# Transformer layer: low-rank GELU feed-forward, causal attention, feed-forward again

A Trainium2 kernel in raw Bass for eight cores, and a series of changes to it. Each change is traced through the code, then its result is given.

The kernel keeps the fp32 residual `x` in SBUF as four chunks of 512 tokens and runs a low-rank feed-forward, causal attention over eight head pairs, and the feed-forward again, with a layer norm before each. Five instruction queues (`PE`, `ACT`, `DVE`, `POOL`, `SP`) are recorded in program order: `do` queues a compute instruction with one semaphore increment and returns a token, and `need` turns tokens into waits. DMAs count by 16 on the semaphores of `Landing`. `stream` walks 32 slots per chunk and runs the side work that `put` placed at each slot, while attention steps pull projections and norms from generators such as `bridge` and `window`. Most users of the eight PSUM banks pass them on through `bank_free`.

## The inputs

The reference program's inputs, by name, type and shape, before any split over the cores:

~~~text
L0_attn_x: float32 [8, 2048, 1024]
L0_attn_Q_w: float32 [16, 1024, 64]
L0_attn_Q_b: float32 [16, 64]
L0_attn_K_w: float32 [16, 1024, 64]
L0_attn_K_b: float32 [16, 64]
L0_attn_V_w: float32 [16, 1024, 64]
L0_attn_V_b: float32 [16, 64]
L0_attn_O_w: float32 [16, 64, 1024]
L0_attn_O_b: float32 [1024]
L0_ffn_U1: float32 [1024, 256]
L0_ffn_V1: float32 [256, 4096]
L0_ffn_b1: float32 [4096]
L0_ffn_U2: float32 [4096, 256]
L0_ffn_V2: float32 [256, 1024]
L0_ffn_b2: float32 [1024]
~~~

## The kernel

This version passes the check below. Parts that the changes do not touch are left out, as marked.

~~~python
import itertools
import numpy as np
import ml_dtypes
import concourse.bass as bass
import concourse.mybir as mybir
from concourse.bass_utils import run_bass_kernel_spmd
F32 = mybir.dt.float32
BF16 = mybir.dt.bfloat16
AF = mybir.ActivationFunctionType
OP = mybir.AluOpType
AX = mybir.AxisListType
S = 2048
D = 1024
NM = D // 128
NP = 8
RK = 256
DF = 4096
NF = DF // 128
TC = 512
NCH = S // TC
EPS = 1e-5
KB = 1024
C_B1, C_B2, C_QB, C_KB, C_OB, NCOL = 0, 32, 40, 48, 56, 64
class Queue:
    def __init__(self, nc, name):
        self.sem = nc.alloc_semaphore("q_" + name)
# ... lines 27 to 30 left out
    def need(self, *tokens):
        for t in tokens:
            if t is None:
                continue
            if isinstance(t, list):
                self.need(*t)
                continue
            sem, val = t
            if self.passed.get(id(sem), 0) >= val:
                continue
            self.passed[id(sem)] = val
            self.items.append(lambda e, sem=sem, val=val: e.wait_ge(sem, val))
    def do(self, fn):
        self.n += 1
        self.items.append(lambda e, fn=fn: fn(e).then_inc(self.sem, 1))
        return (self.sem, self.n)
    def run(self, fn):
        self.items.append(fn)
    def drained(self):
        return (self.sem, self.n)
    def play(self, e):
        for f in self.items:
            f(e)
class Landing:
    def __init__(self, nc, name):
        self.sem = nc.alloc_semaphore("d_" + name)
        self.n = 0
    def load(self, q, out, src):
        self.n += 16
        q.items.append(lambda e, out=out, src=src: e.dma_start(out, src).then_inc(self.sem, 16))
        return (self.sem, self.n)
def build_nc(debug=()):
    nc = bass.Bass("TRN2", target_bir_lowering=False, dynamic_dma_scratch_size=2048)
    def dram(name, shape, dt=F32, kind="ExternalInput"):
        return nc.dram_tensor(name, shape, dt, kind=kind).ap()
# ... lines 66 to 86 left out
    PE, ACT, DVE, POOL, SP = (Queue(nc, n) for n in ("pe", "act", "dve", "pool", "sp"))
# ... lines 88 to 93 left out
    def at(name, shape, dt, off):
        return nc.alloc_sbuf_tensor_at(name, [128] + shape, dt, offset=off)
    R_X, R_YB, R_AT = region(64 * KB), region(32 * KB), region(32 * KB)
    R_V, R_QK, R_PT, R_W = region(24 * KB), region(24 * KB), region(8 * KB), region(16 * KB)
    R_SQ, R_RS, R_VAR = region(8 * KB), region(4 * KB), region(4 * KB)
    R_C = region(5 * KB)
# ... lines 100 to 126 left out
    ps = nc.alloc_psum_tensor("ps", [128, 8, 512], F32)
# ... lines 128 to 132 left out
    def load_x(c, i):
        t_x[c][i] = ld_x[c][i].load(SP, x[:, c, 2 * i:2 * i + 2, :], d_x[c, :, 2 * i:2 * i + 2, :])
    t_eps = POOL.do(lambda e: e.memset(epsc, EPS))
    def ln_cast(c, i, xb, x_ready, free=None, q=DVE):
        q.need(x_ready, free)
        return q.do(lambda e: e.tensor_copy(xb[:, 2 * i:2 * i + 2, :], x[:, c, 2 * i:2 * i + 2, :]))
    def ln_square(q, i, src, ready, free, buf):
        o, a = buf[:, 2 * i:2 * i + 2, :], src[:, 2 * i:2 * i + 2, :]
        q.need(ready, free)
        if q is ACT:
            return q.do(lambda e: e.activation(o, a, AF.Square))
        return q.do(lambda e: e.tensor_tensor(o, a, a, OP.mult))
# ... lines 145 to 155 left out
    def ln_var(slot, b1, t1, b2, t2, free):
        return ln_var2(slot, b2, t2, ln_var1(slot, b1, t1, free))
# ... lines 158 to 187 left out
    def u1_chunk(F, c, banks, xb, ready):
        return [u1_half(F, c, m, banks[m], xb, ready) for m in range(2)]
# ... lines 190 to 227 left out
    def ffn_v2(F, c, m, b):
        PE.need(F["t_qm"][c], F["t_v2"], bank_free[b])
        PE.run(lambda e: e.matmul(ps[:, b, :], F["v2"][:, 0, 128 * m:128 * (m + 1)], F["qm"][:, c % 2, 0, :],
                                  start=True, stop=False))
        t = PE.do(lambda e: e.matmul(ps[:, b, :], F["v2"][:, 1, 128 * m:128 * (m + 1)], F["qm"][:, c % 2, 1, :],
                                     start=False, stop=True))
        if m == NM - 1:
            F["qm_free"][c % 2] = t
        DVE.need(t, F["t_b2"], F["t_xin"][c, m])
        t = DVE.do(lambda e: e.scalar_tensor_tensor(
            x[:, c, m, :], ps[:, b, :], F["b2"][:, m:m + 1], x[:, c, m, :], OP.add, OP.add))
        bank_free[b] = t
        return t
    def new_ffn(**kw):
        F = dict(t_pb={}, t_gelu={}, t_u2={}, t_qm={}, pb_free=[None, None], qm_free=[None, None],
# ... lines 243 to 249 left out
    NST = 6
# ... lines 251 to 286 left out
    def load_v2():
        for r in range(2):
            w_in["v2", r] = stage(d_v2[r])
    def center_v2():
        F1["t_v2"], F1["t_v2r"] = [], []
        for r in range(2):
# ... lines 293 to 304 left out
            t = DVE.do(lambda e, r=r: e.tensor_copy(rmb[:, r, :], rmc[:, r:r + 1].broadcast_to([128, 128])))
            F1["t_v2"].append(t)
    def center_b2():
        DVE.need(t_b2h)
# ... lines 309 to 314 left out
        DVE.need(t)
        F1["t_b2"] = DVE.do(lambda e: e.tensor_scalar(b2c, b2h, mb2, None, OP.subtract))
    u1_cast = []
    for i in range(2):
# ... lines 319 to 333 left out
    DVE.need(t_cs)
    F1["t_u1"] = []
    for i in range(2):
        t = DVE.do(lambda e, i=i: e.tensor_tensor(
            u1b[:, 4 * i:4 * i + 4, :], stg[:, u1_st[i][0], :].rearrange("p (c r) -> p c r", c=4),
            ps[:, 0:1, 0:RK].broadcast_to([128, 4, RK]), OP.subtract))
        F1["t_u1"].append(t)
        st_free[u1_st[i][0]] = t
    bank_free[0] = t
    cast0 += [ln_cast(0, i, xb0, t_x[0][i]) for i in range(1, 4)]
    sq0 = [ln_square(ACT, i, xb0, cast0[i], None, sq) for i in range(4)]
    def pair_mm(b, lhs, tiles, i, ready):
        PE.need(ready)
# ... lines 347 to 355 left out
    for i in range(4):
        t1 = pair_mm(5, lambda k: ones, xb0, i, cast0[i])
        if i == 3:
            t2 = pair_mm(6, lambda k: ones, sq, i, sq0[i])
        for m in range(2):
            tk[m] = pair_mm((7, 3)[m], lambda k, m=m: u1b[:, k, 128 * m:128 * (m + 1)], xb0, i, F1["t_u1"])
        if i < 3:
            pair_mm(6, lambda k: ones, sq, i, sq0[i])
    sq_free = t2
    t_r = ln_rstd(0, 1, ln_var(0, 5, t1, 6, t2, None))
    t_mu = {}
    ld_mu = [Landing(nc, f"mu{i}") for i in range(NCH)]
    def keep_mean(c, b, tok):
        DVE.need(tok, st_free[5] if c >= 2 else None)
        t_mu[c] = DVE.do(lambda e: e.tensor_copy(mu[c], ps[:, b, :]))
        bank_free[b] = [bank_free[b], t_mu[c]]
    L = {"sqf": sq_free, ("c", 0): cast0}
    keep_mean(0, 5, t1)
# ... lines 374 to 376 left out
    cast_v1u2(0)
    u1_evict(F1, 0, (7, 3), tk, t_r)
    load_v1u2(3)
    for i in range(2):
        load_x(1, i)
    DVE.need(t_cols)
    t_b2h = DVE.do(lambda e: e.tensor_scalar(b2h, cols[:, C_B2:C_B2 + 8], 0.5, None, OP.mult))
    t_yb = [None] * NCH
    sq1 = at("sq1", [NM, TC], BF16, R_W + 8 * KB)
    def ln1_prep(c, i):
        t = ln_cast(c, i, yb[:, c], t_x[c][i])
        L.setdefault(("c", c), []).append(t)
        L.setdefault(("s", c), []).append(ln_square(DVE, i, yb[:, c], t, L.get("sq1f"), sq1))
    def ln1_stat(c, b1, b2):
        a = ln_sum(b1, yb[:, c], L["c", c])
        b = ln_sum(b2, sq1, L["s", c])
        L["sq1f"] = b
        L["v", c] = ln_var(0, b1, a, b2, b, F1["rstd0_free"])
        keep_mean(c, b1, a)
    def x_center(c, m):
        DVE.need(t_mu[c], L["c", c][m // 2])
        F1["t_xin"][c, m] = DVE.do(lambda e: e.tensor_tensor(
            x[:, c, m, :], x[:, c, m, :], mu[c], OP.subtract))
    def mean_out(c, b):
        PE.need(F1["t_qm"][c], F1["t_v2"], bank_free[b])
        PE.run(lambda e: e.matmul(ps[:, b, :], rmb[:, 0, :], qm[:, c % 2, 0, :], start=True, stop=False))
        t = PE.do(lambda e: e.matmul(ps[:, b, :], rmb[:, 1, :], qm[:, c % 2, 1, :], start=False, stop=True))
        F1["qm_free"][c % 2] = t
        DVE.need(t, F1["t_b2"], [F1["t_xin"][c, m] for m in range(NM)])
        t = DVE.do(lambda e: e.scalar_tensor_tensor(
            mu[c][0:1], ps[0:1, b, :], mb2[0:1, :], mu[c][0:1], OP.add, OP.add))
        bank_free[b] = t
        SP.need(t)
        L["mud", c] = ld_mu[c].load(SP, s_mu[c:c + 1, :], mu[c][0:1])
    def ln2_tile(c, m, b):
        t = ffn_v2(F1, c, m, b)
        if m % 2:
            def square():
                L.setdefault(("s2", c), []).append(ln_square(ACT, m // 2, x[:, c], t, L["sqf"], sq))
            if c == NCH - 1:
                soon(1500, square)
            else:
                square()
    def ln2_stat(c, b):
        L["sqf"] = t = ln_sum(b, sq, L["s2", c])
        DVE.need(t, L.get("rstd1_free"))
        bank_free[b] = L["v2", c] = DVE.do(lambda e: e.tensor_copy(var[:, 1, :], ps[:, b, :]))
    def ln2_scale(c, m, q=DVE, slot=1):
        q.need(L["r2", c], L["u1", c])
        t = q.do(lambda e: e.tensor_tensor(yb[:, c, m, :], x[:, c, m, :], rstd[:, slot, :], OP.mult))
        L.setdefault(("y", c), []).append(t)
        if m == NM - 1:
            t_yb[c] = L["y", c]
            if slot == 1:
                L["rstd1_free"] = L["y", c]
    def f1_break(c, banks):
        lo = 0 if c + 1 < NCH else 1
        hi = 2 if c >= 1 else 1
        t = ln_rstd(lo, hi, [L.get(("v", c + 1)), L.get(("v2", c - 1))])
        if c >= 1:
            L["r2", c - 1] = t
        if c + 1 < NCH:
            tk = u1_chunk(F1, c + 1, banks, yb[:, c + 1], None)
            L["u1", c + 1] = tk
            u1_evict(F1, c + 1, banks, tk, t)
    L["u1", 0] = tk
    extra = {}
    def put(c, s, fn, *args):
        extra.setdefault(NF * c + s, []).append(lambda: fn(*args))
    for j in range(1, 8):
        put(0, 4 * j - 3, cast_v1u2, j)
# ... lines 448 to 450 left out
    put(0, 5, load_x, 1, 3)
    put(0, 9, load_v1u2, 6)
    put(0, 13, load_v1u2, 7)
    put(0, 17, load_v2)
    for i in range(4):
        put(0, 18 + i, load_x, 2, i)
        put(1, 5 + i, load_x, 3, i)
    for i, s in enumerate((18, 20, 23, 26)):
        put(0, s, ln1_prep, 1, i)
    put(0, 28, ln1_stat, 1, 5, 6)
    put(0, 29, f1_break, 0, (7, 5))
    put(0, 3, center_b2)
    put(0, 31, center_v2)
    for m in range(NM):
        put(0, 4 + 3 * m, x_center, 0, m)
        for c in range(1, NCH):
            put(c, (0, 1, 2, 5, 8, 11, 20, 21)[m], x_center, c, m)
    for c in range(1, NCH):
        for m in range(8):
            put(c, 3 + (3 * m) // 2, ln2_tile, c - 1, m, (7, 5, 6)[m % 3])
        put(c, 15, mean_out, c - 1, 6)
        put(c, 17, ln2_stat, c - 1, 7)
        if c + 1 < NCH:
            for i in range(4):
                put(c, 14 + i, ln1_prep, c + 1, i)
            put(c, 20, ln1_stat, c + 1, 6, 7)
        put(c, 23, f1_break, c, (5, 6))
        for m in range(8):
            put(c, 26 + (3 * m) // 4, ln2_scale, c - 1, m)
    def stream(F, chunks, head=()):
        n = chunks * NF
        for g in range(n + 2):
            if g < n:
                ffn_v1(F, g)
            for fn in extra.pop(g, []):
                fn()
            if g >= 2:
                u = g - 2
                if u % NF == 1:
                    ffn_u2(F, u - 1)
                if u % NF:
                    ffn_u2(F, u)
        assert not extra, extra.keys()
    ld_sc = [Landing(nc, f"sc{i}") for i in range(4)]
    t_sc = []
    def keep_weights():
        SP.need(F1["t_v1"], F1["t_u2w"], F1["t_u1"], F1["t_v2r"])
        t_sc.extend([ld_sc[0].load(SP, s_v1, v1b[:, :, :, :]), ld_sc[1].load(SP, s_u2, u2b[:, :, :]),
                     ld_sc[2].load(SP, s_u1, u1b[:, :, :]), ld_sc[3].load(SP, s_v2, v2r[:, :, :])])
    put(1, 9, keep_weights)
    V = [at(f"V{i}", [16, 2, 192], BF16, R_V + 12 * KB * i) for i in range(2)]
    QZ = [at(f"QZ{i}", [2, S], BF16, R_QK + 12 * KB * i) for i in range(2)]
    KM = [at(f"KM{i}", [S], BF16, R_QK + 12 * KB * i + 8 * KB) for i in range(2)]
# ... lines 504 to 509 left out
    LR = [at("LR0", [TC], F32, R_RS + 2 * KB), at("LR1", [TC], F32, R_VAR + 2 * KB)]
# ... lines 511 to 516 left out
    t_V = {}
    t_QK = {}
    qk_free = [None, None]
    t_nb = {}
# ... lines 521 to 523 left out
    ab_n = [0]
    now = [0.0]
    agenda = []
    def soon(ns, fn):
        agenda.append((now[0] + ns, fn))
    def run_due(upto=None):
        t = now[0] if upto is None else upto
        for a in [a for a in agenda if a[0] <= t]:
            agenda.remove(a)
            a[1]()
    def main_bank():
        ab_n[0] += 1
        return 6 + ab_n[0] % 2
    def side_bank():
        return 6 + (ab_n[0] + 1) % 2
    def w_load(i, src, free=None):
        SP.need(w_stage_free[i], free)
        return ld_w[i].load(SP, wst[:, i], src)
    def w_cast(i, t_ld, dst, free):
        POOL.need(t_ld, free)
        w_stage_free[i] = POOL.do(lambda e: e.tensor_copy(dst, wst[:, i]))
        return w_stage_free[i]
    def qk_proj(p, which, ch, q=DVE, b=None):
        s = (p + 1) % 2
        b = main_bank() if b is None else b
        PE.need(t_w["qk"[which], p], t_yb[ch], bank_free[b])
        t = None
        for k in range(NM):
            f = lambda e, k=k: e.matmul(ps[:, b, :], wqk[:, which, k, :], yb[:, ch, k, :],
                                        start=(k == 0), stop=(k == NM - 1))
            if k < NM - 1:
                PE.run(f)
                yield 1
            else:
                t = PE.do(f)
        if ch == NCH - 1:
            wq_free[which] = t
        if p == 0:
            n = nsqb_n[0] % 3
            nsqb_n[0] += 1
        else:
            n = 4 * which + ch
        nsq, nfree = (nsq_b, nsqb_free) if p == 0 else (nsq_a, nsq_free)
        csl = slice(TC * ch, TC * (ch + 1))
        q.need(t, qk_free[s], t_cols)
        if p == 0 and which == 1:
            q.need(L["mud", 0 if ch < 2 else 1])
        toks = []
        if which == 0:
            for h in range(2):
                r = slice(64 * h, 64 * h + 64)
                toks.append(DVE.do(lambda e, r=r, h=h: e.tensor_scalar(
                    QZ[s][r, h, csl], ps[r, b, :], cols[r, C_QB + p:C_QB + p + 1], None, OP.add)))
        elif q is ACT:
            toks.append(ACT.do(lambda e: e.activation(
                KM[s][:, csl], ps[:, b, :], AF.Identity, bias=cols[:, C_KB + p:C_KB + p + 1])))
        else:
            toks.append(DVE.do(lambda e: e.tensor_scalar(
                KM[s][:, csl], ps[:, b, :], cols[:, C_KB + p:C_KB + p + 1], None, OP.add)))
        bank_free[b] = toks[-1]
        t_QK.setdefault(p, []).extend(toks)
        t_QK[p, which, ch] = toks
        def squares():
            DVE.need(toks, nfree[n] if p or nfree[n] else st_free[3])
            if which == 0:
                for h in range(2):
                    r = slice(64 * h, 64 * h + 64)
                    tn = DVE.do(lambda e, r=r, h=h: e.tensor_tensor(
                        nsq[r, n, :], QZ[s][r, h, csl], QZ[s][r, h, csl], OP.mult))
            else:
                tn = DVE.do(lambda e: e.tensor_tensor(nsq[:, n, :], KM[s][:, csl], KM[s][:, csl], OP.mult))
            L["n", p, which, ch] = (n, tn)
        if p == 0:
            squares()
        else:
            soon(1300, squares)
        yield 1
    def norm(p, which, ch, b=None):
        n, tn = L["n", p, which, ch]
        nsq, nfree = (nsq_b, nsqb_free) if p == 0 else (nsq_a, nsq_free)
        b = side_bank() if b is None else b
        PE.need(tn, bank_free[b])
        t = PE.do(lambda e: e.matmul(ps[:, b, :], blk2, nsq[:, n, :], start=True, stop=True))
        nfree[n] = t
        DVE.need(t)
        j = 4 * which + ch
        t = DVE.do(lambda e: e.tensor_reduce(nmax[:, j:j + 1], ps[:, b, :], AX.X, OP.max))
        bank_free[b] = t
        L["m", p] = t
        yield 1
    def bound(p):
        DVE.need(L["m", p])
        t = DVE.do(lambda e: e.tensor_reduce(ucol[:, 0:2], nmax.rearrange("p (a b) -> p a b", a=2), AX.X, OP.max))
        DVE.need(t)
        t = DVE.do(lambda e: e.scalar_tensor_tensor(ucol[:, 2:3], ucol[:, 0:1], 1e-12, ucol[:, 1:2],
                                                    OP.max, OP.mult))
        DVE.need(t)
        t = DVE.do(lambda e: e.tensor_scalar(ucol[:, 2:3], ucol[:, 2:3], 1e-30, None, OP.max))
        L["b", p] = t
    def bound_root(p):
        ACT.need(L["b", p])
        t = ACT.do(lambda e: e.activation(ucol[:, 3:4], ucol[:, 2:3], AF.Ln))
        ACT.need(t)
        L["u", p] = ACT.do(lambda e: e.activation(ucol[:, 3:4], ucol[:, 3:4], AF.Exp, scale=0.5))
    def bound_out(p):
        b = side_bank()
        PE.need(L["u", p], bank_free[b], t_cf)
        for h in range(2):
            f = lambda e, h=h: e.matmul(ps[:, b, h:h + 1], sel[:, h, :], ucol[:, 3:4], start=True, stop=True)
            if h == 0:
                PE.run(f)
            else:
                t = PE.do(f)
        DVE.need(t, L.get(("qkend", p - 2)))
        t = DVE.do(lambda e: e.tensor_copy(nbias[:, 2 * (p % 2):2 * (p % 2) + 2], ps[:, b, 0:2]))
        bank_free[b] = t
        t_nb[p] = t
        yield 1
    def bound0(cs):
        for c in cs:
            kc = km0[:, c:c + 1]
            DVE.need(L["m", 0])
            if c == 0:
                t = DVE.do(lambda e, kc=kc: e.tensor_copy(kc, nmax[:, 4:5]))
            else:
                t = DVE.do(lambda e, c=c, kc=kc: e.tensor_tensor(kc, km0[:, c - 1:c], nmax[:, 4 + c:5 + c], OP.max))
            DVE.need(t)
            t = DVE.do(lambda e, c=c, kc=kc: e.scalar_tensor_tensor(
                uc0[:, c:c + 1], nmax[:, c:c + 1], 1e-12, kc, OP.max, OP.mult))
        DVE.need(t)
        v = uc0[:, cs[0]:cs[-1] + 1]
        L["b0", cs[0]] = DVE.do(lambda e: e.tensor_scalar(v, v, 1e-30, None, OP.max))
    def bound0_root(cs):
        v = uc0[:, cs[0]:cs[-1] + 1]
        ACT.need(L["b0", cs[0]])
        t = ACT.do(lambda e: e.activation(v, v, AF.Ln))
        ACT.need(t)
        L["u0", cs[0]] = ACT.do(lambda e: e.activation(v, v, AF.Exp, scale=0.5))
    def bound0_out(cs):
        b, n = side_bank(), len(cs)
        v = uc0[:, cs[0]:cs[-1] + 1]
        PE.need(L["u0", cs[0]], bank_free[b], t_cf)
        for h in range(2):
            f = lambda e, h=h: e.matmul(ps[:, b, n * h:n * h + n], sel[:, h, :], v, start=True, stop=True)
            if h == 0:
                PE.run(f)
            else:
                t = PE.do(f)
        DVE.need(t)
        t = DVE.do(lambda e: e.tensor_copy(
            nb0.rearrange("p (h c) -> p h c", h=2)[:, :, cs[0]:cs[-1] + 1],
            ps[:, b, 0:2 * n].rearrange("p (h c) -> p h c", h=2)))
        bank_free[b] = t
        for c in cs:
            t_nb0[c] = t
        yield 1
    t_nb0 = {}
    def v_proj(gr, kt0, b=None):
        b = main_bank() if b is None else b
        PE.need(t_w["v", gr], t_yb[kt0 // 4], bank_free[b])
        for kt in (kt0, kt0 + 1):
            o = 256 * (kt - kt0)
            for k in range(NM):
                f = lambda e, k=k, kt=kt, o=o: e.matmul(
                    ps[:, b, o:o + 256], yb[:, kt // 4, k, 128 * (kt % 4):128 * (kt % 4 + 1)],
                    wvb[:, k, :], start=(k == 0), stop=(k == NM - 1))
                if k < NM - 1:
                    PE.run(f)
                    if k % 2:
                        yield 1
                else:
                    t = PE.do(f)
                    if kt == kt0:
                        yield 1
        DVE.need(t, vslot_free[gr % 2], t_vb[0])
        dst = V[gr % 2][:, kt0:kt0 + 2, :, :].rearrange("p t a (h d) -> p (t a) h d", h=3)[:, :, 0:3:2, :]
        td = DVE.do(lambda e: e.tensor_tensor(
            dst, ps[:, b, :].rearrange("p (a h d) -> p a h d", a=4, h=2),
            vbr[:, :].rearrange("p (a h d) -> p a h d", a=4, h=2), OP.add))
        t_V[gr, kt0] = t_V[gr, kt0 + 1] = td
        bank_free[b] = td
        if kt0 == 14:
            wv_free[0] = t
        yield 1
    def norm_mid(p, main, which):
        u = 0
        for _ in main:
            yield 1
            u += 1
            if u == 4:
                for w, ch in which:
                    yield from norm(p, w, ch)
    def go(gen):
        for _ in gen:
            pass
    def wqk_load(p, which):
        L["wl", p, which] = w_load(which, (d_wq if which == 0 else d_wk)[p])
    def wqk_cast(p, which):
        t_w["qk"[which], p] = w_cast(which, L["wl", p, which], wqk[:, which], wq_free[which])
    def wv_load(gr, j):
        L["vl", gr, j] = w_load(j, d_wv[2 * gr + j])
    def wv_cast(gr, j):
        t_w.setdefault(("v", gr), []).append(
            w_cast(j, L["vl", gr, j], wvb[:, :, 128 * j:128 * (j + 1)], wv_free[0]))
    t_vb = [None]
    def vb_load(gr):
        SP.need(L.get(("vbuse", gr - 1)))
        ld_vb.load(SP, vbr[:, 0:256], d_vb[0:1, 256 * gr:256 * (gr + 1)].partition_broadcast(128))
        t_vb[0] = ld_vb.load(SP, vbr[:, 256:512], d_vb[0:1, 256 * gr:256 * (gr + 1)].partition_broadcast(128))
    t_one, t_z = [], []
    def v_ones(i):
        POOL.need(st_free, L.get(("v1f", i)))
        t_one.append(POOL.do(lambda e: e.memset(V[i][:, :, :, 64:128], 1.0)))
    def q_zeros(i):
        for h in range(2):
            r = slice(64 - 64 * h, 128 - 64 * h)
            POOL.need(POOL.drained())
            t_z.append(POOL.do(lambda e, h=h, r=r: e.memset(QZ[i][r, h, :], 0.0)))
        POOL.need(POOL.drained())
    first = [(d_wq, 0, wqk[:, 0]), (d_wk, 0, wqk[:, 1]), (d_wv, 0, wvb[:, :, 0:128]), (d_wv, 1, wvb[:, :, 128:256])]
    t_first = {}
    def first_load(n):
        i = n % 3
        SP.need(st_free[i])
        t_first[n] = ld_st[i].load(SP, stg[:, i, :], first[n][0][first[n][1]].rearrange("p a f -> p (a f)"))
    def first_cast(n):
        i = n % 3
        POOL.need(t_first[n], t_sc)
        dst = first[n][2]
        st_free[i] = POOL.do(lambda e: e.tensor_copy(dst, stg[:, i, :].rearrange("p (a f) -> p a f", a=NM)))
        if n < 2:
            t_w["qk"[n], 0] = st_free[i]
        else:
            t_w.setdefault(("v", 0), []).append(st_free[i])
    def first_stage():
        w_stage_free[0] = w_stage_free[1] = L["sq1f"]
# ... lines 760 to 764 left out
    put(1, 12, vb_load, 0)
    put(1, 12, lambda: t_cf.append(ld_cf.load(SP, sel[:, :, :], d_cf)))
    for n in range(4):
        put(2, n, first_cast, n)
        if n == 0:
            put(2, 0, first_load, 3)
    put(2, 4, v_ones, 0)
    put(2, 5, q_zeros, 1)
    put(2, 22, first_stage)
    put(2, 18, lambda: go(qk_proj(0, 0, 0, b=5)))
    put(2, 25, lambda: go(qk_proj(0, 1, 0, b=7)))
    put(2, 27, lambda: go(norm(0, 0, 0, 5)))
    put(2, 28, lambda: go(norm(0, 1, 0, 6)))
    put(2, 29, lambda: go(v_proj(0, 0, 7)))
    put(2, 31, lambda: go(v_proj(0, 2, 5)))
    put(3, 16, lambda: go(qk_proj(0, 0, 1, b=5)))
    put(3, 19, lambda: go(qk_proj(0, 1, 1, b=6)))
    put(3, 21, lambda: go(norm(0, 0, 1, 7)))
    put(3, 23, lambda: go(v_proj(0, 4, 5)))
    put(3, 24, lambda: go(norm(0, 1, 1, 6)))
    put(3, 27, bound0, (0, 1))
    put(3, 31, bound0_root, (0, 1))
    vslot_free = [t_one, t_one]
    stream(F1, NCH)
    POOL.need(F1["t_u2"][127], F1["t_gelu"][127])
    q_zeros(0)
    for b in range(3):
        bank_free[b] = [F1["t_gelu"][g] for g in range(125, 128) if g % 3 == b]
    def bridge():
        yield from v_proj(0, 6)
        for m in range(NM):
            if m == 1:
                yield from bound0_out((0, 1))
            ln2_tile(3, m, main_bank())
            yield 1
            yield 1
        mean_out(3, main_bank())
        L["v1f", 1] = [F1["qm_free"][1], L["mud", 2], L["mud", 3]]
        qk_free[0] = [t_z[2:], F1["qm_free"][1]]
        yield 1
        yield 1
        yield from qk_proj(0, 0, 2)
        if len(L["s2", 3]) < 4:
            run_due(1e12)
        b = main_bank()
        L["sqf"] = t = ln_sum(b, sq, L["s2", 3])
        def root():
            ACT.need(t, t_eps, F1["rstd0_free"])
            bank_free[b] = tl = ACT.do(lambda e: e.activation(var[:, 0, :], ps[:, b, :], AF.Ln, bias=epsc))
            ACT.need(tl)
            L["r2", 3] = ACT.do(lambda e: e.activation(rstd[:, 0, :], var[:, 0, :], AF.Exp, scale=-0.5))
            for m in range(NM):
                soon(1500 + 700 * m, lambda m=m: ln2_scale(3, m, DVE, 0))
        for m in range(NM):
            yield 1
        soon(400, root)
        yield from qk_proj(0, 1, 2, ACT)
        yield from norm_mid(0, v_proj(0, 8), [(0, 2)])
        yield from norm_mid(0, v_proj(0, 10), [(1, 2)])
        bound0((2,))
        soon(1500, lambda: bound0_root((2,)))
        while t_yb[3] is None:
            run_due(agenda[0][0])
        yield from qk_proj(0, 0, 3)
        wqk_cast(1, 0)
        if ("u0", 2) not in L:
            run_due(1e12)
        yield from bound0_out((2,))
        yield from qk_proj(0, 1, 3, ACT)
        wqk_cast(1, 1)
        yield from norm_mid(0, v_proj(0, 12), [(0, 3)])
        yield from norm_mid(0, v_proj(0, 14), [(1, 3)])
        bound0((3,))
        soon(1500, lambda: bound0_root((3,)))
        L["vbuse", 0] = t_V[0, 15]
        L["v1f", 1].append(nsqb_free)
        v_ones(1)
    ORDER = [(0, 0), (1, 0), (0, 1), (1, 1), (2, 0), (2, 1), (3, 0), (3, 1)]
    ORDER7 = [(0, 0), (0, 1), (1, 0), (1, 1), (2, 0), (2, 1), (3, 0), (3, 1)]
# ... lines 844 to 847 left out
            for r in range(n):
                steps.append((p, c, h, r, n, 8 * p + it))
    t_s, t_e, t_av = {}, {}, {}
    LR_free = [L["rstd1_free"], L["rstd1_free"]]
    later = {}
    t_at = {}
    LAG = 3
    def tile_cols(c, kt):
        return max(0, 128 * (kt - 4 * c))
    def qk_step(i):
        p, c, h, r, n, it = steps[i]
        s = (p + 1) % 2
        lo = 256 if r == n - 1 else 0
        sl = i % 2
        if p == 0:
            PE.need(t_z[:2], t_QK[0, 0, c], [t_QK[0, 1, j] for j in range(c + 1)])
        PE.need(t_e.get(i - 2), t_QK[p] if p else None)
        if i < 2:
            PE.need(bank_free[2 * sl], bank_free[2 * sl + 1])
        t = None
        for j in range(2):
            kt = 2 * r + j
            f = lambda e, j=j, kt=kt: e.matmul(
                ps[:, 2 * sl + j, lo:TC], KM[s][:, 128 * kt:128 * (kt + 1)],
                QZ[s][:, h, TC * c + lo:TC * (c + 1)], start=True, stop=True)
            if j == 0:
                PE.run(f)
            else:
                t = PE.do(f)
        now[0] += 218 if r == n - 1 else 431
        t_s[i] = t
        ACT.need(t, t_av.get(i - 4), t_nb[p] if p else t_nb0[c])
# ... lines 880 to 886 left out
        if r >= n - 2:
            f = 0 if r == n - 2 else 2
            v = pt[:, i % 4, :, :].rearrange("p a (b t) -> p (a b) t", t=128)[:, f:f + 6:5, :]
            POOL.need(t_e[i])
            L["pt", i] = POOL.do(lambda e, v=v: e.tensor_tensor(v, v, mask, OP.mult))
        if r == n - 1 and (i + 1 == len(steps) or steps[i + 1][0] != p):
            L["qkend", p] = t_e[i]
            qk_free[s] = t
    def av_step(i):
# ... lines 896 to 898 left out
        if r == 0:
            PE.need(bank_free[b])
        PE.need(L["pt", i], [t_V[gr, 2 * r + j] for j in range(2)], t_one)
        t = None
        for j in range(2):
# ... lines 904 to 910 left out
            else:
                t = PE.do(f)
        now[0] += 218 if r == n - 1 else 380 if r == n - 2 else 431
        t_av[i] = t
        if r < n - 1:
# ... lines 916 to 930 left out
        if i + 1 < len(steps) and steps[i + 1][4] == 2:
            invert()
            later.setdefault(i + LAG + 1, []).append(multiply)
        else:
            later.setdefault(i + LAG + 1, []).append(invert)
            later.setdefault(i + LAG + 2, []).append(multiply)
        if i + 1 == len(steps) or steps[i + 1][0] != p:
            if p % 2:
                vslot_free[gr % 2] = [t]
    def bound0_last():
        if ("u0", 3) not in L:
            run_due(1e12)
        yield from bound0_out((3,))
    def window(p):
        gr = p // 2 + 1
        new = p % 2 == 0 and gr < 4
        more = p + 2 < NP
        mains = [(lambda w=w, ch=ch: qk_proj(p + 1, w, ch)) for w in range(2) for ch in range(4)]
        if gr < 4:
            mains += [(lambda kt=kt: v_proj(gr, kt)) for kt in range(8 * (p % 2), 8 * (p % 2) + 8, 2)]
        after = {}
        if new:
# ... lines 953 to 961 left out
            after[8] = lambda: wqk_load(p + 2, 1)
            after[10] = lambda: wqk_cast(p + 2, 1)
        if p == 0:
            yield from bridge()
        if -1 in after:
            after[-1]()
        pend, square_at, bank_at, root_at = list(range(8)), {}, 0.0, None
        def one_norm(n):
            nonlocal root_at, bank_at
            if ("n", p + 1, n // 4, n % 4) not in L:
                run_due(1e12)
            yield from norm(p + 1, n // 4, n % 4)
            bank_at = now[0] + 1300
            if n == 7:
                bound(p + 1)
                root_at = now[0] + 2700
        def small(n, u):
            nonlocal root_at
            if pend and now[0] >= max(bank_at, square_at.get(pend[0], 1e12)) and (u <= 5 or n >= 9):
                yield from one_norm(pend.pop(0))
            elif root_at is not None and ("u", p + 1) not in L and now[0] >= root_at:
                bound_root(p + 1)
                root_at += 1200
            elif root_at is not None and ("u", p + 1) in L and now[0] >= max(root_at, bank_at) and u <= 5:
                root_at = None
                yield from bound_out(p + 1)
        for n, mk in enumerate(mains):
            u = 0
            for _ in mk():
                yield 1
                u += 1
                if p == 0 and n == 0 and u == 7:
                    yield from bound0_last()
                elif u < 8:
                    yield from small(n, u)
            bank_at = now[0] + (2300 if n < 4 else 1500)
            if n < 8:
                square_at[n] = now[0] + (3800 if n < 4 else 2900)
            if n in after:
                after[n]()
        while pend:
            yield from one_norm(pend.pop(0))
        if ("b", p + 1) in L and ("u", p + 1) not in L:
# ... lines 1005 to 1019 left out
    ld_wo = [Landing(nc, f"wo{i}") for i in range(3)]
    F2 = new_ffn(b2=b2h, t_b2=t_b2h, u1=u1c, v1=v1c, u2=u2c, v2=v2c, hb=hb2, pb=pb2, qm=qm2)
    t_wo = [None] * NM
    t_x2 = [[None] * NM for _ in range(NCH)]
    wos_free = [None] * 3
    WO = (2, 3, 4, 5, 6, 7, 0, 1)
    def wo_load(n):
        SP.need(wos_free[n % 3], vslot_free[0])
        L["wo", n] = ld_wo[n % 3].load(SP, wos[:, n % 3], d_wo[WO[n]])
    def wo_cast(n):
        m = WO[n]
# ... lines 1031 to 1034 left out
    def o_mm(c, m, b, ks):
        PE.need(t_wo[m])
        t = None
        for k in ks:
# ... lines 1039 to 1044 left out
            else:
                t = PE.do(f)
        if t is None:
            return
        DVE.need(t, t_cols)
        t = DVE.do(lambda e: e.scalar_tensor_tensor(
            x[:, c, m, :], ps[:, b, :], cols[:, C_OB + m:C_OB + m + 1], x[:, c, m, :], OP.add, OP.add))
        bank_free[b] = t
        t_x2[c][m] = t
        yield 1
    def o_proj(c, m, b=None):
        b = main_bank() if b is None else b
        PE.need(bank_free[b])
        yield from o_mm(c, m, b, range(NP))
# ... lines 1059 to 1065 left out
    def ln3_cast(c, i):
        if ("c3", c) not in L:
            L["c3", c], L["s3", c] = [None] * 4, [None] * 4
        t = ln_cast(c, i, xb3[c % 2], t_x2[c][2 * i:2 * i + 2], L.get(("xb3f", c % 2)))
        L["c3", c][i] = t
        L["s3", c][i] = ln_square(POOL, i, xb3[c % 2], t, [nsq_free, L.get("sq3f")], sq)
    ln3_prep = ln3_cast
    def ffn2_weights():
        SP.need(L["ybend"], t_sc)
        F2["t_v1"] = [ld_sc[0].load(SP, v1c[:, :, :, :], s_v1)] * 8
        F2["t_u2w"] = [ld_sc[1].load(SP, u2c[:, :, :], s_u2)] * 8
        SP.need(L["qk6"])
        F2["t_u1"] = ld_sc[2].load(SP, u1c[:, :, :], s_u1)
    def window7():
# ... lines 1080 to 1092 left out
        b1 = main_bank()
        t1 = ln_sum(b1, xb3[0], L["c3", 0])
        for m in range(NM):
            yield 1
# ... lines 1097 to 1099 left out
        b2 = main_bank()
        t2 = ln_sum(b2, sq, L["s3", 0])
        L["sq3f"] = t2
        for m in range(NM):
# ... lines 1104 to 1107 left out
        L["r3", 0] = ln_rstd(0, 1, v)
        F2["pb_free"][0] = wos_free
        for n in range(2):
            yield from o_proj(2, WO[n])
        tk = []
        for m in range(2):
            b = main_bank()
            tk.append(u1_half(F2, 0, m, b, xb3[0], None))
            for _ in range(NM):
                yield 1
            u1_evict_half(F2, 0, m, b, tk[m], L["r3", 0])
        L["xb3f", 0] = tk
        for n in range(2, NM):
# ... lines 1121 to 1132 left out
    t_c0 = [None]
    win, acc, want, share = None, 0, 0, {}
    def spread(p, first, last, units):
        spare = []
        for k in range(first, last):
            i = 40 * p + k
            r, n = steps[i][3:5]
            act = 580 if r == n - 1 else 1020
            pe = 218 if r == n - 1 else 431
            for d, t in ((0, 600), (1, 620)):
                j = i - LAG - d
                if j >= 0 and steps[j][3] == steps[j][4] - 1:
                    act += t
            if i >= LAG:
                r, n = steps[i - LAG][3:5]
                pe += 218 if r == n - 1 else 380 if r == n - 2 else 431
            spare.append(act - pe)
        lo, hi = -2000.0, 8000.0
        for _ in range(60):
            mid = (lo + hi) / 2
            lo, hi = (mid, hi) if sum(max(0.0, mid + v) for v in spare) < 216.0 * units else (lo, mid)
        f = [max(0.0, hi + v) / 216.0 for v in spare]
        f = [0.5 * f[j] + 0.25 * (f[max(j - 1, 0)] + f[min(j + 1, len(f) - 1)]) for j in range(len(f))]
        return dict(zip(range(first, last), itertools.accumulate(f)))
    def pull(upto):
        nonlocal acc
        while acc < upto:
            got = next(win, None)
            if not got:
                return
            acc += got
            now[0] += 216 * got
            run_due()
    for i in range(len(steps) + LAG + 3):
        if i < len(steps):
            p, c, h, r, n, it = steps[i]
            k = i - 40 * p
            if k == 0:
                if win is not None:
                    pull(10 ** 6)
                if p == NP - 1:
                    L["ybend"] = wq_free
                    L["qk6"] = qk_free[1]
                    L["xb3f", 0] = qk_free[1]
                    L["xb3f", 1] = wos_free
                win = window(p) if p < NP - 1 else window7()
                acc = 0
                if p == 0:
                    share = {k: 13 + 4 * k if k < 4 else 25 + 6.5 * (k - 3) for k in range(12)}
                    share.update({k: 77 + v for k, v in spread(p, 12, 38, 19 + 96 + 9).items()})
                elif p < NP - 2:
                    share = spread(p, 0, 38, 96 + 9)
                elif p == NP - 2:
                    share = spread(p, 0, 35, 64 + 9)
                else:
                    share = {k: min(14, 1.8 * k) for k in range(9)}
                    share.update({k: 14 + v for k, v in spread(p, 9, 40, 210).items()})
                    t_c0[0] = 1e12
            if (p, k) == (NP - 1, 9):
                t_c0[0] = 0.0
            if (p, k) in hooks:
                hooks[p, k]()
            while p == 0 and c not in t_nb0:
                pull(acc + 1)
            qk_step(i)
            want = share.get(k, 0)
        elif i == len(steps):
            pull(10 ** 6)
# ... lines 1201 to 1217 left out
    ACT.do(lambda e: e.activation(small[:, 25:26], epsc, AF.Gelu_apprx_tanh))
    go(win)
    F2["t_v2"] = None
    SP.need(t_av[len(steps) - 1], t_at[7, 3, 1])
    F2["t_v2"] = ld_sc[3].load(SP, v2c[:, :, :], s_v2)
    F2["qm_free"] = [[t_av[len(steps) - 1]], [t_av[len(steps) - 1]]]
    for g in range(-4, 0):
        F2["t_u2"][g] = t_av[len(steps) - 1]
    F2["pb_free"][1] = wos_free
    ld_out = Landing(nc, "out")
    mu2 = at("mu2", [2, TC], F32, R_V + 20 * KB)
    ld_mu2 = [Landing(nc, f"mu2{i}") for i in range(2)]
    t_mu2 = {}
    def mean_load(c):
        SP.need(L["mud", c], t_av[len(steps) - 1], [F2["t_xin"][c - 2, m] for m in range(NM)] if c >= 2 else None)
        t_mu2[c] = ld_mu2[c % 2].load(SP, mu2[:, c % 2, :], s_mu[c:c + 1, :].partition_broadcast(128))
    def mean_in(c, m):
        DVE.need(t_mu2[c], L["c3", c][m // 2], t_x2[c][m])
        F2["t_xin"][c, m] = DVE.do(lambda e: e.tensor_tensor(
            x[:, c, m, :], x[:, c, m, :], mu2[:, c % 2, :], OP.add))
    def out_tile(c, m, b):
        t = ffn_v2(F2, c, m, b)
        SP.need(t)
        ld_out.load(SP, d_out[c, :, m, :], x[:, c, m, :])
    def f2_stat(c, b1, b2):
        a = ln_sum(b1, xb3[c % 2], L["c3", c])
        b = ln_sum(b2, sq, L["s3", c])
        L["sq3f"] = b
        L["v3", c] = ln_var(0, b1, a, b2, b, F2["rstd0_free"])
    def f2_break(c):
        t = ln_rstd(0, 1, L["v3", c + 1])
        tk = u1_chunk(F2, c + 1, (6, 7), xb3[(c + 1) % 2], None)
        L["xb3f", (c + 1) % 2] = tk
        u1_evict(F2, c + 1, (6, 7), tk, t)
    extra = {}
    for c in range(NCH):
        if c >= 1:
            for m in range(8):
                put(c, 4 + m, out_tile, c - 1, m, (7, 5, 6)[m % 3])
        if c + 1 < NCH:
            if c >= 1:
                for i in range(4):
                    put(c, 8 + 2 * i, ln3_prep, c + 1, i)
            put(c, 18, f2_stat, c + 1, 5, 6)
            put(c, 21, f2_break, c)
        put(c, 0, mean_load, c)
        for m in range(8):
            put(c, 22 + m, mean_in, c, m)
    stream(F2, NCH)
    for m in range(NM):
        out_tile(3, m, (5, 6, 7)[m % 3])
    SP.need((ld_out.sem, ld_out.n))
    with nc.Block() as blk:
        blk.sync(SP.play)
        blk.tensor(PE.play)
        blk.scalar(ACT.play)
        blk.vector(DVE.play)
        blk.gpsimd(POOL.play)
    return nc
def host_inputs(inputs):
    f = lambda n: np.asarray(inputs["L0_" + n])
    x = f("attn_x")
    def proj(w):
# ... lines 1281 to 1296 left out
    common = dict(
# ... lines 1298 to 1304 left out
        cbf=cbf.astype(ml_dtypes.bfloat16), cf=cf, of=np.full((128, 128), 1.0 / D, np.float32))
    return [dict(common, x=c(x[b].reshape(NCH, TC, NM, 128).transpose(0, 3, 2, 1))) for b in range(8)]
def kernel(**inputs):
    in_maps = host_inputs(inputs)
# ... lines 1309 to 1315 left out
~~~

## The check

Each version is built for the chip and then run in the instruction-level simulator with its race detector on. The run must end, and the outputs must be finite and agree with the reference within bounds. A version can fail by a data race (a PSUM bank conflict among them), a semaphore race, a deadlock, NaN or inf, wrong values, a read of memory that it has not written, or a refusal by the build. The simulator fills memory that was never written with NaN and refuses most reads of bytes that still belong to an earlier tile.

## Change 1, to the kernel above

~~~diff
--- before.py
+++ after.py
@@ -464,12 +464,12 @@
     for m in range(NM):
         put(0, 4 + 3 * m, x_center, 0, m)
         for c in range(1, NCH):
-            put(c, (0, 1, 2, 5, 8, 11, 20, 21)[m], x_center, c, m)
+            put(c, (0, 1, 2, 5, 8, 11, 20, 21)[m] if c > 1 else (4, 7, 10, 13, 16, 19, 20, 21)[m], x_center, c, m)
     for c in range(1, NCH):
         for m in range(8):
-            put(c, 3 + (3 * m) // 2, ln2_tile, c - 1, m, (7, 5, 6)[m % 3])
-        put(c, 15, mean_out, c - 1, 6)
-        put(c, 17, ln2_stat, c - 1, 7)
+            put(c, (3 if c > 1 else 5) + (3 * m) // 2, ln2_tile, c - 1, m, (7, 5, 6)[m % 3])
+        put(c, 15 if c > 1 else 17, mean_out, c - 1, 6)
+        put(c, 17 if c > 1 else 18, ln2_stat, c - 1, 7)
         if c + 1 < NCH:
             for i in range(4):
                 put(c, 14 + i, ln1_prep, c + 1, i)
@@ -731,9 +731,10 @@
         ld_vb.load(SP, vbr[:, 0:256], d_vb[0:1, 256 * gr:256 * (gr + 1)].partition_broadcast(128))
         t_vb[0] = ld_vb.load(SP, vbr[:, 256:512], d_vb[0:1, 256 * gr:256 * (gr + 1)].partition_broadcast(128))
     t_one, t_z = [], []
-    def v_ones(i):
+    def v_ones(i, k=None):
         POOL.need(st_free, L.get(("v1f", i)))
-        t_one.append(POOL.do(lambda e: e.memset(V[i][:, :, :, 64:128], 1.0)))
+        v = V[i] if k is None else V[i][:, 4 * k:4 * k + 4]
+        t_one.append(POOL.do(lambda e: e.memset(v[:, :, :, 64:128], 1.0)))
     def q_zeros(i):
         for h in range(2):
             r = slice(64 - 64 * h, 128 - 64 * h)
~~~

For chunk 1 the change spreads the x_center calls over later slots and delays ln2_tile, mean_out and ln2_stat of chunk 0, and it gives v_ones an optional slice argument that no call uses. Two things are to be checked: whether banks 5, 6 and 7 still pass between ln2_tile, mean_out, ln2_stat and ln1_stat through bank_free, and whether every F1["t_xin"][1, m] exists before ln2_tile(1, m) needs it.

In chunk 1 the eight `ln2_tile` calls of chunk 0 sit at slots 5, 6, 8, 9, 11, 12, 14 and 15 on banks `(7, 5, 6)[m % 3]`. `mean_out` takes bank 6 at slot 17, `ln2_stat` bank 7 at 18, `ln1_stat` of chunk 2 banks 6 and 7 at 20, and `f1_break` banks 5 and 6 at 23. `ffn_v2` and `mean_out` put `bank_free[b]` in their `PE.need` and then store the DVE token that emptied the bank; `ln2_stat` stores its DVE copy. Each bank meets its users in the same sequence as before, so each finds its predecessor's token. The four squares, at slots 6, 9, 12 and 15, come before `ln2_stat`.

`x_center(1, m)` reads `t_mu[1]`, set by `ln1_stat` at chunk 0 slot 28, and `L["c", 1]`, complete at slot 26. Its slots end at 21 of chunk 1, and `ln2_tile(1, 0)` looks up its token first, in chunk 2 at slot 3. `v_ones` with `k` as None still covers all of `V[i]`.

Verdict: it passes the check.

Result: the version passed the check.

## Change 2, to the kernel above

~~~diff
--- before.py
+++ after.py
@@ -394,8 +394,8 @@
         L["v", c] = ln_var(0, b1, a, b2, b, F1["rstd0_free"])
         keep_mean(c, b1, a)
     def x_center(c, m):
-        DVE.need(t_mu[c], L["c", c][m // 2])
-        F1["t_xin"][c, m] = DVE.do(lambda e: e.tensor_tensor(
+        POOL.need(t_mu[c], L["c", c][m // 2])
+        F1["t_xin"][c, m] = POOL.do(lambda e: e.tensor_tensor(
             x[:, c, m, :], x[:, c, m, :], mu[c], OP.subtract))
     def mean_out(c, b):
         PE.need(F1["t_qm"][c], F1["t_v2"], bank_free[b])
@@ -412,7 +412,8 @@
         t = ffn_v2(F1, c, m, b)
         if m % 2:
             def square():
-                L.setdefault(("s2", c), []).append(ln_square(ACT, m // 2, x[:, c], t, L["sqf"], sq))
+                q = ACT if c == NCH - 1 else POOL
+                L.setdefault(("s2", c), []).append(ln_square(q, m // 2, x[:, c], t, L["sqf"], sq))
             if c == NCH - 1:
                 soon(1500, square)
             else:
@@ -463,8 +464,9 @@
     put(0, 31, center_v2)
     for m in range(NM):
         put(0, 4 + 3 * m, x_center, 0, m)
-        for c in range(1, NCH):
-            put(c, (0, 1, 2, 5, 8, 11, 20, 21)[m], x_center, c, m)
+        put(1, 14 + m, x_center, 1, m)
+        put(1, 24 + m, x_center, 2, m)
+        put(2, 22 + m, x_center, 3, m)
     for c in range(1, NCH):
         for m in range(8):
             put(c, 3 + (3 * m) // 2, ln2_tile, c - 1, m, (7, 5, 6)[m % 3])
@@ -804,6 +806,7 @@
         yield 1
         yield 1
         yield from qk_proj(0, 0, 2)
+        yield from qk_proj(0, 1, 2, ACT)
         if len(L["s2", 3]) < 4:
             run_due(1e12)
         b = main_bank()
@@ -814,17 +817,14 @@
             ACT.need(tl)
             L["r2", 3] = ACT.do(lambda e: e.activation(rstd[:, 0, :], var[:, 0, :], AF.Exp, scale=-0.5))
             for m in range(NM):
-                soon(1500 + 700 * m, lambda m=m: ln2_scale(3, m, DVE, 0))
+                ln2_scale(3, m, POOL if m % 2 else DVE, 0)
         for m in range(NM):
             yield 1
-        soon(400, root)
-        yield from qk_proj(0, 1, 2, ACT)
+        root()
         yield from norm_mid(0, v_proj(0, 8), [(0, 2)])
         yield from norm_mid(0, v_proj(0, 10), [(1, 2)])
         bound0((2,))
         soon(1500, lambda: bound0_root((2,)))
-        while t_yb[3] is None:
-            run_due(agenda[0][0])
         yield from qk_proj(0, 0, 3)
         wqk_cast(1, 0)
         if ("u0", 2) not in L:
@@ -981,7 +981,7 @@
                 yield from one_norm(pend.pop(0))
             elif root_at is not None and ("u", p + 1) not in L and now[0] >= root_at:
                 bound_root(p + 1)
-                root_at += 1200
+                root_at += 900
             elif root_at is not None and ("u", p + 1) in L and now[0] >= max(root_at, bank_at) and u <= 5:
                 root_at = None
                 yield from bound_out(p + 1)
@@ -1178,10 +1178,10 @@
                 win = window(p) if p < NP - 1 else window7()
                 acc = 0
                 if p == 0:
-                    share = {k: 13 + 4 * k if k < 4 else 25 + 6.5 * (k - 3) for k in range(12)}
-                    share.update({k: 77 + v for k, v in spread(p, 12, 38, 19 + 96 + 9).items()})
+                    share = {k: 6.0 * (k + 1) for k in range(12)}
+                    share.update({k: 72 + v for k, v in spread(p, 12, 37, 24 + 96 + 9).items()})
                 elif p < NP - 2:
-                    share = spread(p, 0, 38, 96 + 9)
+                    share = spread(p, 0, 37, 96 + 9)
                 elif p == NP - 2:
                     share = spread(p, 0, 35, 64 + 9)
                 else:
@@ -1232,8 +1232,8 @@
         SP.need(L["mud", c], t_av[len(steps) - 1], [F2["t_xin"][c - 2, m] for m in range(NM)] if c >= 2 else None)
         t_mu2[c] = ld_mu2[c % 2].load(SP, mu2[:, c % 2, :], s_mu[c:c + 1, :].partition_broadcast(128))
     def mean_in(c, m):
-        DVE.need(t_mu2[c], L["c3", c][m // 2], t_x2[c][m])
-        F2["t_xin"][c, m] = DVE.do(lambda e: e.tensor_tensor(
+        POOL.need(t_mu2[c], L["c3", c][m // 2], t_x2[c][m])
+        F2["t_xin"][c, m] = POOL.do(lambda e: e.tensor_tensor(
             x[:, c, m, :], x[:, c, m, :], mu2[:, c % 2, :], OP.add))
     def out_tile(c, m, b):
         t = ffn_v2(F2, c, m, b)
@@ -1262,7 +1262,7 @@
             put(c, 21, f2_break, c)
         put(c, 0, mean_load, c)
         for m in range(8):
-            put(c, 22 + m, mean_in, c, m)
+            put(c, 20 + m, mean_in, c, m)
     stream(F2, NCH)
     for m in range(NM):
         out_tile(3, m, (5, 6, 7)[m % 3])
~~~

The change moves x_center, mean_in, most ln2_tile squares and half of the last ln2_scale calls to POOL, calls root directly after an earlier qk_proj(0, 1, 2, ACT), and retunes slots and pacing. Two things are to be checked: whether tokens order every access to x, mu and sq that now crosses engines, and whether t_yb[3] and bank_free[b] are set before their next users are queued.

`x_center` queues `POOL.need(t_mu[c], L["c", c][m // 2])`, the DVE copy into `mu` and the cast that read `x`; its new slots follow each chunk's `ln1_stat`. `ffn_v2` waits for `F["t_xin"][c, m]` before it rewrites `x`, and `mean_out` for all eight before it writes `mu[c][0:1]`. A POOL square waits for `t`, the later of the DVE updates of its two tiles, and for `L["sqf"]`, the PE token of the last sum over `sq`; chunk 3's ACT squares wait on the same key. POOL `ln2_scale` waits for `L["r2", 3]`, whose chain starts from those squares of `x`. `mean_in` waits for `t_x2[c][m]` and the cast, and `mean_load` for the `t_xin` of chunk `c - 2`.

`root()` runs before `v_proj(0, 8)` is pulled. It sets `bank_free[b] = tl` for bank 7, and its eight direct `ln2_scale` calls end by setting `t_yb[3]`. `v_proj(0, 8)` takes bank 6 and finds the K projection's ACT token; its `norm` takes bank 7 and finds `tl`. `qk_proj(0, 0, 3)` finds `t_yb[3]` filled.

Verdict: it passes the check.

Result: the version passed the check.

## Change 3, on top of change 2

~~~diff
--- before.py
+++ after.py
@@ -783,20 +783,19 @@
     put(3, 19, lambda: go(qk_proj(0, 1, 1, b=6)))
     put(3, 21, lambda: go(norm(0, 0, 1, 7)))
     put(3, 23, lambda: go(v_proj(0, 4, 5)))
-    put(3, 24, lambda: go(norm(0, 1, 1, 6)))
+    put(3, 24, lambda: go(v_proj(0, 6, 7)))
+    put(3, 25, lambda: go(norm(0, 1, 1, 6)))
     put(3, 27, bound0, (0, 1))
-    put(3, 31, bound0_root, (0, 1))
     vslot_free = [t_one, t_one]
     stream(F1, NCH)
     POOL.need(F1["t_u2"][127], F1["t_gelu"][127])
     q_zeros(0)
     for b in range(3):
         bank_free[b] = [F1["t_gelu"][g] for g in range(125, 128) if g % 3 == b]
+    bound0_root((0, 1))
     def bridge():
-        yield from v_proj(0, 6)
+        yield from bound0_out((0, 1))
         for m in range(NM):
-            if m == 1:
-                yield from bound0_out((0, 1))
             ln2_tile(3, m, main_bank())
             yield 1
             yield 1
@@ -860,7 +859,7 @@
         lo = 256 if r == n - 1 else 0
         sl = i % 2
         if p == 0:
-            PE.need(t_z[:2], t_QK[0, 0, c], [t_QK[0, 1, j] for j in range(c + 1)])
+            PE.need(t_z, t_QK[0, 0, c], [t_QK[0, 1, j] for j in range(c + 1)])
         PE.need(t_e.get(i - 2), t_QK[p] if p else None)
         if i < 2:
             PE.need(bank_free[2 * sl], bank_free[2 * sl + 1])
@@ -974,7 +973,7 @@
             bank_at = now[0] + 1300
             if n == 7:
                 bound(p + 1)
-                root_at = now[0] + 2700
+                root_at = now[0] + 2300
         def small(n, u):
             nonlocal root_at
             if pend and now[0] >= max(bank_at, square_at.get(pend[0], 1e12)) and (u <= 5 or n >= 9):
~~~

The change moves v_proj(0, 6) into the F1 stream on bank 7, runs bound0_root((0, 1)) after that stream and bound0_out((0, 1)) first in bridge, widens the t_z wait, and shortens one delay. Two things are to be checked: whether bank 7 is released by each user before norm, v_proj and bound0_out write it, and whether qk_step's wait on all of t_z can always be met.

In chunk 3 bank 7 goes from `ln2_stat` at slot 17 to `norm(0, 0, 1, 7)` at 21, which waits on `bank_free[7]` and leaves its `tensor_reduce` token. `v_proj(0, 6, 7)` at 24 waits on that token and on `t_yb[1]`, filled in chunk 2, and leaves `td`. `norm(0, 1, 1, 6)` at 25 uses bank 6, freed by the K evacuation queued at 19, and still precedes `bound0` at 27, so `bound0_root` finds `L["b0", 0]` and sets `L["u0", 0]`. `bound0_out` opens `bridge` with `ab_n[0]` at 0, so `side_bank()` is 7 and it waits on `td`. The first `main_bank()` also gives 7, and `ln2_tile(3, 0)` waits on the copy that `bound0_out` left.

`t_z` has four tokens: two from `q_zeros(1)` at chunk 2 slot 5 and two from `q_zeros(0)` right after `stream(F1, NCH)`. The last two wait on `F1["t_u2"][127]`, `F1["t_gelu"][127]` and POOL itself, all queued before any `qk_step`. PE therefore waits only for work that needs none of its later instructions.

Verdict: it passes the check.

Result: the version passed the check.

## Change 4, on top of change 3

~~~diff
--- before.py
+++ after.py
@@ -407,7 +407,7 @@
             mu[c][0:1], ps[0:1, b, :], mb2[0:1, :], mu[c][0:1], OP.add, OP.add))
         bank_free[b] = t
         SP.need(t)
-        L["mud", c] = ld_mu[c].load(SP, s_mu[c:c + 1, :], mu[c][0:1])
+        L["mud", c] = ld_mu[c % 2].load(SP, s_mu[c:c + 1, :], mu[c][0:1])
     def ln2_tile(c, m, b):
         t = ffn_v2(F1, c, m, b)
         if m % 2:
~~~

The change makes the s_mu stores in mean_out use ld_mu[c % 2], so chunks 0 and 2 share one semaphore and chunks 1 and 3 share another. Two things are to be checked: whether a wait on L["mud", 1] is passed before mean_out(3) starts its store on that semaphore, and whether a wait on L["mud", 0] is passed before mean_out(2) starts its store.

`L["mud", 1]` is the value 16 on `ld_mu[1]`, and `mean_out(3)` now raises the same semaphore to 32. In `bridge`, `mean_out(3, main_bank())` is queued before `qk_proj(0, 1, 2, ACT)`, whose `q.need(L["mud", 0 if ch < 2 else 1])` makes ACT wait for 16. Chunk 3's store is held on SP by `SP.need(t)`, a DVE token that needs the PE sums, `F1["t_b2"]` and eight `t_xin`. Of the `L["mud", c]` tokens, the earlier K projections, `ch` 0 and 1, waited only on `L["mud", 0]`. SP issues the two stores in order, but issue is not completion, so both can be in flight when ACT waits. The Trainium skill's page "DMA: Bandwidth & Descriptors" says each store's increments arrive in parts, so parts of two stores can fill one count.

`L["mud", 0]` holds. `qk_proj(0, 1, 0, b=7)` at chunk 2 slot 25 waits for it on DVE. The DVE write in `mean_out(2)`, chunk 3 slot 15, comes behind that wait and gates the second store.

On `ld_mu[1]`, reaching 16 does not show that chunk 1's store has finished.

Verdict: it fails with a semaphore race.

Result: the version failed with a semaphore race.

~~~text
SemaphoreRace: Activation (I-5872) waits for semaphore $133 d_mu1 >= 16, which can be met by SP (I-174) (incremented it to 16) and also by SP (I-181) (incremented it to 32): on hardware the wait may pass after either.
~~~
